# A change to a kernel

A Trainium2 kernel in raw Bass. Each change is traced through the code before it is run; then its result is given, and at the end why.

## The inputs

The reference program's inputs, by name, type and shape:

~~~text
x: float32 [128, 64, 384]
adj: float32 [128, 64, 64]
L0_gnn_Wl: float32 [2, 384, 384]
L0_gnn_bl: float32 [2, 384]
L0_gnn_Ws: float32 [2, 384, 384]
L0_gnn_bs: float32 [2, 384]
L0_gnn_Wr: float32 [2, 384, 384]
L0_gnn_br: float32 [2, 384]
L0_gnn_ln_w: float32 [2, 384]
L0_gnn_ln_b: float32 [2, 384]
L1_gnn_W_left: float32 [384, 384]
L1_gnn_b_left: float32 [384]
L1_gnn_W_self: float32 [384, 384]
L1_gnn_b_self: float32 [384]
L1_gnn_W_right: float32 [384, 384]
L1_gnn_b_right: float32 [384]
L1_gnn_gamma: float32 [384]
L1_gnn_beta: float32 [384]
~~~

## The kernel

This version passes the check below. Parts that the changes do not touch are left out, as marked.

~~~python
import concourse.bass as bass
from concourse import mybir
from contextlib import ExitStack
F32 = mybir.dt.float32
F32R = mybir.dt.float32r
ALU = mybir.AluOpType
ACT = mybir.ActivationFunctionType
AX = mybir.AxisListType
P = 128
NODES = 64
D = 384
CH = D // P
DX = D + 2
TILES = 64
PAIRS = TILES // 2
PHASES = 3
STEPS = PHASES * PAIRS
SCALE = float(D) ** -0.5
LN_EPS = 1e-5
GNN_EPS = 1e-12
GUARD = 1e-10
WARM_UP = 3
HI, LO = 0, 1
LEFT, RIGHT, SELF = 0, 1, 2
ROW_GAMMA, ROW_BETA, ROW_LEFT, ROW_RIGHT, ROW_SELF = range(5)
PIECES = 3 * CH
Q = 32
QUARTERS = P // Q
RUN = 2 * CH * Q
PASSES = ((HI, HI), (HI, LO), (LO, HI))
HALVES = (slice(0, NODES), slice(NODES, P))
class Step:
    def __init__(self, phase, half, parity):
        self.half, self.parity = half, parity
        self.n = 2 * half + parity
        self.phase = self.n // PAIRS if isinstance(half, int) else phase
        self.g = self.n - PAIRS * self.phase
        self.bounded = self.phase != 1
        self.normal = self.n - (PAIRS if self.phase == 2 else 0)
    def before_bounded(self):
        return self.normal if self.bounded else PAIRS
    def ahead(self, k):
        parity = self.parity + k
        return Step(self.phase, self.half + parity // 2, parity % 2)
    def exists(self):
        return not isinstance(self.n, int) or 0 <= self.n < STEPS
    def tile(self, k):
        return 2 * self.n + k
    def slot(self, k):
        return bass.ds(2 * self.g + k, 1)
def at_least(eng, sem, value):
    if not isinstance(value, int) or value > 0:
        eng.wait_ge(sem, value)
PIECES_IN = {1: 2, PAIRS - 4: 1, PAIRS - 3: 2, PAIRS - 2: 2, PAIRS - 1: 2}
def pieces_of(s):
    if not isinstance(s.n, int) or s.phase + 1 == PHASES or s.g not in PIECES_IN:
        return []
    first = sum(count for g, count in PIECES_IN.items() if g < s.g)
    return [(s.phase + 1, first + i) for i in range(PIECES_IN[s.g])]
# ... lines 60 to 67 left out
        for half in (last - 1, last):
            body(Step(phase, half, 0))
            body(Step(phase, half, 1))
def adj_gnn_program(nc, x, adj, weights, vectors, identity, triangles, out):
    x_pairs = x.rearrange("(g k p) d -> g p k d", k=2, p=P)
    out_pairs = out.rearrange("(g k p) d -> g p k d", k=2, p=P)
    squares = nc.dram_tensor("squares", (2, P, QUARTERS, RUN), F32, kind="Internal").ap()
    ctx = ExitStack()
    with ctx:
        def sb(name, shape, dt=F32):
            return ctx.enter_context(nc.sbuf_tensor(name, shape, dt))
        def bank(name):
            return ctx.enter_context(nc.psum_tensor(name, [P, 512], F32))
        def sem(name):
            return ctx.enter_context(nc.semaphore(name))
# ... lines 83 to 87 left out
        tri = sb("tri", [P, 5, NODES])
# ... lines 89 to 91 left out
        side_parts = sb("side_parts", [P, 2, 2, DX], F32R)
        score = sb("score", [P, 2, NODES])
        edge = sb("edge", [P, 2, NODES])
        cross = sb("cross", [P, 2, P], F32R)
        own_edge = sb("own_edge", [P, 2, NODES])
        edge_block = sb("edge_block", [P, 2, 2, P])
        attn_t = sb("attn_t", [P, 2, 2, 2, P], F32R)
        adj_in = sb("adj_in", [P, 2, NODES])
        context = sb("context", [P, 2, D])
        row_max = sb("row_max", [P, 2])
        total = sb("total", [P, 2, 2])
        diag = sb("diag", [P, 2, 2])
        den = sb("den", [P, 2])
# ... lines 105 to 115 left out
        minus_half, ln_eps, gate = scalars[:, 0:2], scalars[:, 2:4], scalars[:, 4:8]
        ident = ident_r[:, :].bitcast(F32)
        first_raw = rows[:, TILES - PIECES:TILES]
        side_bank = [[bank("left_bank0"), bank("left_bank1")], [bank("right_bank0"), bank("right_bank1")]]
        context_bank = [bank("context_bank0"), bank("context_bank1")]
        score_bank = bank("score_bank")
        edge_bank = bank("edge_bank")
        first_bank = [edge_bank, score_bank]
        scores4 = score_bank[:, :].rearrange("p (k a j) -> p k a j", k=2, a=2)
        source = nodes[:, :].rearrange("p (k d) -> p k d", k=2)
        source_blocks = nodes[:, :].rearrange("p (n q y) -> p q n y", q=QUARTERS, y=Q)
        moved = nodes[:, :].rearrange("p (a e) -> p a e", a=QUARTERS)
# ... lines 128 to 135 left out
        adj_arrived = sem("adj_arrived")
# ... lines 137 to 160 left out
        cross_turned = sem("cross_turned")
        score_summed = sem("score_summed")
        max_done = sem("max_done")
        shift_done = sem("shift_done")
        exp_done = sem("exp_done")
        edge_done = sem("edge_done")
        own_done = sem("own_done")
        diag_done = sem("diag_done")
        den_done = sem("den_done")
        den_sq_done = sem("den_sq_done")
        blocks_placed = sem("blocks_placed")
        edges_moved = sem("edges_moved")
        attn_hi = sem("attn_hi")
        attn_lo = sem("attn_lo")
        side_product = [sem("left_product"), sem("right_product")]
# ... lines 176 to 182 left out
        context_product = sem("context_product")
# ... lines 184 to 190 left out
        def vector_row(phase, v, extra=0):
            return vector_rows[:, phase % 2, v * D:(v + 1) * D + extra]
        def node_rows(s, part):
            return node_t[:, s.parity, :, :, part].rearrange("p k c (a r) -> p (k c) a r", r=Q)
        def piece_part(phase, i, part):
            return weight[:, phase % 2, i // CH, i % CH, part]
        block = ctx.enter_context(nc.Block())
        @block.sync
        def _(sp):
            def load_x(s):
                at_least(sp, in_stats_done, 2 * s.n - 2)
                sp.dma_start(rows[:, bass.ds(2 * s.g, 2), :],
                             x_pairs[bass.ds(s.g, 1)].rearrange("g p k d -> p (g k) d")).then_inc(x_in[s.parity], 16)
            def load_residual(s):
                at_least(sp, post_done, s.tile(0) - 2)
                sp.dma_start(rows[:, bass.ds(2 * s.g, 2), :],
                             x_pairs[bass.ds(s.g, 1)].rearrange("g p k d -> p (g k) d")).then_inc(residual_in[s.parity], 16)
            def load_adj(s):
                at_least(sp, edge_done, s.n)
                sp.dma_start(adj_in[:, :, :], adj[int(s.bounded), :, bass.ds(2 * s.g, 2), :]).then_inc(adj_arrived, 16)
            def load_piece(phase, i):
                n = (phase - 1) * PIECES + i
                at_least(sp, piece_lo, n - 1)
                sp.dma_start(piece[:, n % 2], weights[phase, i]).then_inc(piece_in[n % 2], 16)
            def load_bias_rows(phase):
                if phase > 1:
                    for side in (LEFT, RIGHT):
                        sp.wait_ge(side_seeded[side], 2 * PAIRS * (phase - 1))
                    sp.wait_ge(self_seeded, 2 * PAIRS * (phase - 1))
                sp.dma_start(vector_rows[:, phase % 2, ROW_LEFT * D:(ROW_SELF + 1) * D].rearrange("p (v d) -> p v d", d=D),
                             vectors[phase, ROW_LEFT:ROW_SELF + 1].partition_broadcast(P)).then_inc(bias_rows_in[phase % 2], 16)
            def load_norm_rows(phase):
                if phase > 1:
                    sp.wait_ge(post_done, 2 * PAIRS * (phase - 1))
                sp.dma_start(vector_rows[:, phase % 2, ROW_GAMMA * D:(ROW_BETA + 1) * D].rearrange("p (v d) -> p v d", d=D),
                             vectors[phase, ROW_GAMMA:ROW_BETA + 1].partition_broadcast(P)).then_inc(norm_rows_in[phase % 2], 16)
            def store(s):
                at_least(sp, post_done, s.tile(2))
                sp.dma_start(out_pairs[bass.ds(s.g, 1)].rearrange("g p k d -> p (g k) d"), rows[:, bass.ds(2 * s.g, 2), :])\
                  .then_inc(out_written[s.parity], 16)
            def write_squares(s):
                sp.dma_start(squares[s.parity], turned[:, :, :]).then_inc(squares_out, 16)
            def read_squares(s):
                for q in range(QUARTERS):
                    sp.dma_start(moved[q * Q:(q + 1) * Q], squares[s.parity].rearrange("(a y) q e -> q y a e", y=Q)[q])\
                      .then_inc(nodes_in, 16)
            def body(s):
                prev, nxt, after, third, fourth = s.ahead(-1), s.ahead(1), s.ahead(2), s.ahead(3), s.ahead(4)
                if fourth.exists() and fourth.phase == 0:
                    load_x(fourth)
                if nxt.exists():
                    load_adj(nxt)
                for phase, i in pieces_of(s):
                    load_piece(phase, i)
                if s.phase == 1:
                    load_residual(s)
                if isinstance(s.n, int) and s.g == PAIRS - 3 and s.phase + 1 < PHASES:
                    load_bias_rows(s.phase + 1)
                    load_norm_rows(s.phase + 1)
                if third.exists():
                    sp.wait_ge(nodes_turned, third.n - 1)
                elif after.exists():
                    sp.wait_ge(node_lo, after.n)
                    sp.wait_ge(squares_out, 16 * (after.n - 1))
                if after.exists():
                    read_squares(after)
                if third.exists():
                    write_squares(third)
                if prev.exists() and prev.phase == 2:
                    store(prev)
            def load_first(w):
                sp.dma_start(first_raw[:, w * CH:(w + 1) * CH], weights[0, w * CH:(w + 1) * CH].rearrange("c p e -> p c e"))\
                  .then_inc(first_in[w], 16)
            def load_first_bias(w):
                sp.dma_start(vector_row(0, ROW_LEFT + w), vectors[0, ROW_LEFT + w].partition_broadcast(P)).then_inc(first_bias_in[w], 16)
# ... lines 266 to 271 left out
            load_adj(Step(0, 0, 0))
            sp.dma_start(tri[:, :, :], triangles).then_inc(triangles_in, 16)
            load_first(SELF)
            load_first_bias(SELF)
# ... lines 276 to 282 left out
            for k in range(2):
                sp.wait_ge(post_done, final.tile(k) + 1)
                sp.dma_start(out_pairs[final.g, :, k], rows[:, 2 * final.g + k]).then_inc(out_written[final.parity], 16)
            sp.wait_ge(out_written[0], 16 * PAIRS // 2)
            sp.wait_ge(out_written[1], 16 * (PAIRS // 2 + 1))
        @block.tensor
        def _(pe):
            def transpose_first(s):
                at_least(pe, score_summed, 2 * s.n)
                for k in range(2):
                    pe.wait_ge(source_ready, s.tile(k) + 1)
                    for c in range(CH):
                        mm = nc.tensor.transpose(first_bank[k][:, c * P:(c + 1) * P], source[:, k, c * P:(c + 1) * P], ident)
                    mm.then_inc(first_moved, 1)
            def scores(s):
                pe.wait_ge(node_hi, s.n + 1)
                pe.wait_ge(node_lo, s.n + 1)
                at_least(pe, score_summed, 2 * s.n)
                for k in range(2):
                    for c in range(CH):
                        t = node_t[:, s.parity, k, c].rearrange("p a r -> p (a r)")
                        mm = nc.tensor.matmul(score_bank[:, k * 256:(k + 1) * 256], t[:, 0:P], t,
                                              start=(k == 0 and c == 0), stop=(c == CH - 1), skip_group_check=True)
                mm.then_inc(scored, 1)
            def turn_cross(s):
                pe.wait_ge(cross_copied, s.n + 1)
                for k in range(2):
                    mm = nc.tensor.matmul(score_bank[:, k * 256:k * 256 + P], cross[:, k], ident_r[:, :],
                                          start=False, stop=True, skip_group_check=True)
                mm.then_inc(cross_turned, 1)
            def edges_ready(s):
                pe.wait_ge(blocks_placed, s.n + 1)
                pe.wait_ge(attn_lo, s.n)
            def transpose_edges(s, k, ul):
                at = (2 * k + ul) * P
                mm = nc.tensor.transpose(edge_bank[:, at:at + P], edge_block[:, k, ul], ident)
                if (k, ul) == (1, 1):
                    mm.then_inc(edges_moved, 1)
            def project(s, k, w, bank, done, edges=False):
                for c in range(CH):
                    for a, b in PASSES:
                        mm = nc.tensor.matmul(bank[:, 0:D], node_t[:, s.parity, k, c, a], weight[:, s.phase % 2, w, c, b],
                                              start=False, stop=(c, a) == (CH - 1, LO), skip_group_check=True)
                        if (c, a) == (CH - 1, LO):
                            mm.then_inc(done, 1)
                        if edges and c < 2 and a == HI:
                            transpose_edges(s, c, b)
            def weights_split(s, k, w):
                if isinstance(s.n, int) and s.g == 0 and k == 0:
                    if s.phase == 0:
                        pe.wait_ge(first_lo[w], CH)
                    else:
                        pe.wait_ge(piece_lo, (s.phase - 1) * PIECES + (w + 1) * CH)
            def project_side(s, k, side, edges=False):
                pe.wait_ge(node_hi, s.n + 1)
                pe.wait_ge(node_lo, s.n + 1)
                pe.wait_ge(side_seeded[side], s.tile(k) + 1)
                weights_split(s, k, side)
                if edges:
                    edges_ready(s)
                project(s, k, side, side_bank[side][k], side_product[side], edges=edges)
            def project_self(s, k):
                pe.wait_ge(self_seeded, s.tile(k) + 1)
                weights_split(s, k, SELF)
                project(s, k, SELF, context_bank[k], self_product)
            def weigh(s, k):
                pe.wait_ge(attn_hi, s.n + 1)
                pe.wait_ge(attn_lo, s.n + 1)
                pe.wait_ge(self_scaled, s.tile(k) + 1)
                for side in (RIGHT, LEFT):
                    triangle = 1 - side if s.bounded else side
                    pe.wait_ge(side_hi[side], s.tile(k) + 1)
                    pe.wait_ge(side_lo[side], s.tile(k) + 1)
                    for a, b in PASSES:
                        mm = nc.tensor.matmul(context_bank[k][:, 0:DX], attn_t[:, a, k, triangle], side_parts[:, side, b],
                                              start=False, stop=(side == LEFT and a == LO), skip_group_check=True)
                mm.then_inc(context_product, 1)
            def body(s):
                prev, nxt = s.ahead(-1), s.ahead(1)
                project_side(s, 0, RIGHT)
                if prev.exists():
                    weigh(prev, 1)
                project_side(s, 0, LEFT, edges=not s.bounded)
                if isinstance(s.n, int) and s.n == 0:
                    transpose_first(nxt)
                project_self(s, 0)
                if nxt.exists():
                    scores(nxt)
                project_side(s, 1, RIGHT)
                if nxt.exists():
                    turn_cross(nxt)
                weigh(s, 0)
                project_side(s, 1, LEFT)
                project_self(s, 1)
            def open_bank(bank):
                return nc.tensor.matmul(bank[:, :], edge_block[:, 0, 0],
                                        edge_block[:, :, :, :].rearrange("p k u r -> p (k u r)"), start=True, stop=True)
            pe.wait_ge(consts_set, 1)
            for k in range(2):
                open_bank(side_bank[RIGHT][k])
                open_bank(side_bank[LEFT][k])
                mm = open_bank(context_bank[k])
            mm.then_inc(banks_open, 1)
            pe.wait_ge(ident_rounded, 1)
            start = Step(0, 0, 0)
            transpose_first(start)
# ... lines 389 to 394 left out
        def _(act):
            def fill_source(s, k):
                if isinstance(s.n, int) and s.n in (1, 2):
                    act.wait_ge(first_moved, 2 * s.n)
                elif isinstance(s.n, int) and s.n == 3:
                    act.wait_ge(nodes_turned, 1)
                elif not isinstance(s.n, int) or s.n > 3:
                    act.wait_ge(node_lo, s.n - 1)
                if s.phase == 1:
                    nc.scalar.activation(source[:, k:k + 1], rows[:, s.slot(k)], ACT.Relu).then_inc(source_ready, 1)
                else:
                    act.wait_ge(in_shift_done, s.normal + 1)
                    nc.scalar.activation(source[:, k:k + 1], rows[:, s.slot(k)], ACT.Relu, bias=in_shift[:, k:k + 1],
                                         scale=in_rstd[:, k:k + 1]).then_inc(source_ready, 1)
            def split_nodes(s):
                act.wait_ge(nodes_in, 16 * QUARTERS * (s.n - 1))
                nc.scalar.activation(node_rows(s, HI), moved_rows, ACT.Copy).then_inc(node_hi, 1)
            def split_first_nodes(s):
                for k in range(2):
                    act.wait_ge(first_moved, s.tile(k) + 1)
                    nc.scalar.activation(node_t[:, s.parity, k, :, HI], first_bank[k][:, 0:D].rearrange("p (c r) -> p c r", c=CH), ACT.Copy)\
                      .then_inc(first_rounded if k == 0 else node_hi, 1)
            def copy_cross(s):
                act.wait_ge(scored, s.n + 1)
                at_least(act, score_summed, 2 * s.n)
                nc.scalar.activation(cross[:, :, :], scores4[:, :, 1, :], ACT.Copy).then_inc(cross_copied, 1)
            def exponentials(s):
                if s.bounded:
                    act.wait_ge(score_summed, 2 * s.n + 2)
                else:
                    act.wait_ge(shift_done, s.n + 1 - PAIRS)
                at_least(act, den_done, s.tile(0) - 2)
                for k in range(2):
                    nc.scalar.activation(score[:, k], score[:, k], ACT.Exp, scale=SCALE,
                                         accum_out=total[:, s.parity, k:k + 1]).then_inc(exp_done, 1)
            def split_edges(s):
                if s.bounded:
                    act.wait_ge(blocks_placed, s.n + 1)
                    at_least(act, context_product, s.tile(0))
                    blocks = edge_block[:, :, :, :].rearrange("p k u r -> p (k u r)")
                else:
                    act.wait_ge(edges_moved, s.n + 1 - PAIRS)
                    blocks = edge_bank[:, :]
                nc.scalar.activation(attn_t[:, HI].rearrange("p k u r -> p (k u r)"), blocks, ACT.Copy).then_inc(attn_hi, 1)
            def bias_row_here(s, k, w):
                if isinstance(s.n, int) and s.g == 0 and k == 0:
                    act.wait_ge(first_bias_in[w] if s.phase == 0 else bias_rows_in[s.phase % 2], 16)
            def seed_side(s, k, side):
                bias_row_here(s, k, side)
                at_least(act, side_lo[side], s.tile(k) - 1)
                nc.scalar.activation(side_bank[side][k][:, 0:D], vector_row(s.phase, ROW_LEFT + side), ACT.Copy)\
                  .then_inc(side_seeded[side], 1)
            def split_side(s, k, side):
                act.wait_ge(side_product[side], s.tile(k) + 1)
                at_least(act, context_product, s.tile(k))
                nc.scalar.activation(side_parts[:, side, HI, 0:D], side_bank[side][k][:, 0:D], ACT.Copy).then_inc(side_hi[side], 1)
            def seed_self(s, k):
                bias_row_here(s, k, SELF)
                at_least(act, centred, s.tile(k) - 1)
                nc.scalar.activation(context_bank[k][:, 0:DX], vector_row(s.phase, ROW_SELF, 2), ACT.Copy)\
                  .then_inc(self_seeded, 1)
            def scale_self(s, k):
                act.wait_ge(self_product, s.tile(k) + 1)
                act.wait_ge(diag_done, s.n + 1)
                nc.scalar.activation(context_bank[k][:, 0:DX], context_bank[k][:, 0:DX], ACT.Identity,
                                     scale=diag[:, s.parity, k:k + 1]).then_inc(self_scaled, 1)
            def split_piece(phase, i):
                n = (phase - 1) * PIECES + i
                act.wait_ge(piece_in[n % 2], 16 * (n // 2 + 1))
                nc.scalar.activation(piece_part(phase, i, HI), piece[:, n % 2], ACT.Copy).then_inc(piece_hi, 1)
            def split_first(w):
                act.wait_ge(first_in[w], 16)
                for i in range(w * CH, (w + 1) * CH):
                    nc.scalar.activation(piece_part(0, i, HI), first_raw[:, i], ACT.Copy).then_inc(first_hi[w], 1)
            def first_step(s):
                nxt, second, third = s.ahead(1), s.ahead(2), s.ahead(3)
# ... lines 471 to 490 left out
            def body(s):
                if isinstance(s.n, int) and s.n == 0:
                    return first_step(s)
                nxt, third = s.ahead(1), s.ahead(3)
                pieces = pieces_of(s)
                if nxt.exists():
                    split_nodes(nxt)
                split_side(s, 0, RIGHT)
                seed_self(s, 0)
                if third.exists():
                    fill_source(third, 0)
                    fill_source(third, 1)
                if s.bounded:
                    split_edges(s)
                split_side(s, 0, LEFT)
                if not s.bounded:
                    split_edges(s)
                seed_side(s, 1, RIGHT)
                scale_self(s, 0)
                if nxt.exists():
                    copy_cross(nxt)
                seed_side(s, 1, LEFT)
                if len(pieces) > 0:
                    split_piece(*pieces[0])
                split_side(s, 1, RIGHT)
                seed_self(s, 1)
                if nxt.exists():
                    exponentials(nxt)
                    seed_side(nxt, 0, RIGHT)
                split_side(s, 1, LEFT)
                if len(pieces) > 1:
                    split_piece(*pieces[1])
                if nxt.exists():
                    seed_side(nxt, 0, LEFT)
                scale_self(s, 1)
            act.wait_ge(identity_in, 16)
            nc.scalar.activation(ident_r[:, :], context[:, 0, 0:P], ACT.Copy).then_inc(ident_rounded, 1)
            start = Step(0, 0, 0)
            fill_source(start, 0)
            fill_source(start, 1)
            split_first_nodes(start)
            act.wait_ge(banks_open, 1)
            seed_side(start, 0, RIGHT)
            split_first(RIGHT)
# ... lines 535 to 543 left out
        def _(dve):
            def input_stats(s, k):
                if s.phase == 0:
                    dve.wait_ge(x_in[s.parity], 16 * (s.half + 1))
                at_least(dve, in_rstd_done, s.normal)
                nc.vector.bn_stats(in_stats[:, k], rows[:, s.slot(k)]).then_inc(in_stats_raw, 1)
            def gather_input(s, k):
                dve.wait_ge(in_stats_raw, 2 * s.normal + k + 1)
                nc.vector.memset(gate[:, k:k + 1], 0.0)
                nc.vector.bn_aggr(in_moments[:, k], in_stats[:, k]).then_inc(in_stats_done, 1)
            def input_shift(s):
                dve.wait_ge(in_rstd_done, s.normal + 1)
                at_least(dve, source_ready, s.tile(0))
                nc.vector.scalar_tensor_tensor(in_shift[:, :], in_moments[:, :, 0], -1.0, in_rstd[:, :],
                                               ALU.mult, ALU.mult).then_inc(in_shift_done, 1)
            def turn_nodes(s):
                dve.wait_ge(source_ready, s.tile(2))
                at_least(dve, squares_out, 16 * (s.n - 2))
                nc.vector.transpose(turned[:, :, :], source_blocks).then_inc(nodes_turned, 1)
            def split_nodes(s):
                dve.wait_ge(node_hi, s.n + 1)
                nc.vector.tensor_tensor(node_rows(s, LO), moved_rows, node_rows(s, HI).bitcast(F32), ALU.subtract).then_inc(node_lo, 1)
            def split_first_nodes(s):
                for k in range(2):
# ... lines 568 to 571 left out
                    mm = nc.vector.tensor_tensor(node_t[:, s.parity, k, :, LO],
                                                 first_bank[k][:, 0:D].rearrange("p (c r) -> p c r", c=CH),
                                                 node_t[:, s.parity, k, :, HI].bitcast(F32), ALU.subtract)
                mm.then_inc(node_lo, 1)
            def sum_scores(s):
                dve.wait_ge(cross_turned, s.n + 1)
                for h, half in enumerate(HALVES):
                    nc.vector.tensor_tensor(score[half], scores4[half, :, 0, h * NODES:(h + 1) * NODES],
                                            cross[half, :, h * NODES:(h + 1) * NODES].bitcast(F32),
                                            ALU.add).then_inc(score_summed, 1)
            def row_maximum(s):
                dve.wait_ge(score_summed, 2 * s.n + 2)
                nc.vector.tensor_reduce(row_max[:, :], score[:, :, :], op=ALU.max, axis=AX.X).then_inc(max_done, 1)
            def shift_scores(s):
                dve.wait_ge(max_done, s.n + 1 - PAIRS)
                nc.vector.tensor_tensor(score[:, :, :], score[:, :, :],
                                        row_max[:, :].unsqueeze(2).to_broadcast([P, 2, NODES]),
                                        ALU.subtract).then_inc(shift_done, 1)
            def mask_edges(s):
                dve.wait_ge(exp_done, 2 * s.n + 2)
                dve.wait_ge(adj_arrived, 16 * (s.n + 1))
                at_least(dve, blocks_placed, s.n)
                at_least(dve, own_done, s.n)
                nc.vector.tensor_tensor(edge[:, :, :], score[:, :, :], adj_in[:, :, :], ALU.mult).then_inc(edge_done, 1)
            def denominator(s, k):
                dve.wait_ge(context_product, s.tile(k) + 1)
                dve.wait_ge(exp_done, 2 * s.n + 2)
                at_least(dve, den_sq_done, s.n)
                nc.vector.scalar_tensor_tensor(den[:, k:k + 1], total[:, s.parity, k:k + 1], GUARD, context_bank[k][:, D:D + 1],
                                               ALU.mult, ALU.add).then_inc(den_done, 1)
            def diagonal(s):
                dve.wait_ge(own_done, s.n + 1)
                nc.vector.tensor_reduce(diag[:, s.parity], own_edge[:, :, :], op=ALU.add, axis=AX.X).then_inc(diag_done, 1)
            def squared_denominator(s):
                dve.wait_ge(den_done, s.tile(2))
                at_least(dve, spread_done, s.n)
                nc.vector.tensor_tensor(den_sq[:, :], den[:, :], den[:, :], ALU.mult).then_inc(den_sq_done, 1)
            def split_first(w):
                for i in range(CH):
                    dve.wait_ge(first_hi[w], i + 1)
                    nc.vector.tensor_tensor(piece_part(0, w * CH + i, LO), first_raw[:, w * CH + i],
                                            piece_part(0, w * CH + i, HI).bitcast(F32), ALU.subtract).then_inc(first_lo[w], 1)
            def split_edges(s):
                dve.wait_ge(attn_hi, s.n + 1)
                blocks = edge_block[:, :, :, :].rearrange("p k u r -> p (k u r)") if s.bounded else edge_bank[:, :]
                nc.vector.tensor_tensor(attn_t[:, LO].rearrange("p k u r -> p (k u r)"), blocks,
                                        attn_t[:, HI].rearrange("p k u r -> p (k u r)").bitcast(F32),
                                        ALU.subtract).then_inc(attn_lo, 1)
            def split_side(s, k, side):
                dve.wait_ge(side_hi[side], s.tile(k) + 1)
                nc.vector.tensor_tensor(side_parts[:, side, LO, 0:D], side_bank[side][k][:, 0:D],
                                        side_parts[:, side, HI, 0:D].bitcast(F32), ALU.subtract).then_inc(side_lo[side], 1)
            def context_stats(s, k):
                dve.wait_ge(context_product, s.tile(k) + 1)
                nc.vector.bn_stats(stats[:, k], context_bank[k][:, 0:D]).then_inc(stats_done, 1)
            def gather_moments(s, k):
                dve.wait_ge(stats_done, s.tile(k) + 1)
                nc.vector.memset(gate[:, 2 + k:3 + k], 0.0)
                nc.vector.bn_aggr(moments[:, k], stats[:, k]).then_inc(moments_done, 1)
            def spreads(s):
                dve.wait_ge(moments_done, s.tile(2))
                dve.wait_ge(den_sq_done, s.n + 1)
                nc.vector.scalar_tensor_tensor(spread[:, :], den_sq[:, :], GNN_EPS, moments[:, :, 1],
                                               ALU.mult, ALU.add).then_inc(spread_done, 1)
            def centre(s, k):
                if isinstance(s.n, int) and s.g == 0:
                    dve.wait_ge(norm_rows_in[s.phase % 2], 16 * (s.phase // 2 + 1))
                dve.wait_ge(moments_done, s.tile(k) + 1)
                at_least(dve, post_done, s.tile(k) - 1)
                nc.vector.scalar_tensor_tensor(context[:, k], context_bank[k][:, 0:D], moments[:, k, 0:1],
                                               vector_row(s.phase, ROW_GAMMA),
                                               ALU.subtract, ALU.mult).then_inc(centred, 1)
            def norm(s, k):
                dve.wait_ge(rstd_done, s.n + 1)
                dve.wait_ge(centred, s.tile(k) + 1)
                to, done = (rows[:, s.slot(k)], post_done) if s.phase == 0 else (context[:, k:k + 1], normed)
                nc.vector.scalar_tensor_tensor(to, context[:, k:k + 1], rstd[:, k:k + 1],
                                               vector_row(s.phase, ROW_BETA).unsqueeze(1),
                                               ALU.mult, ALU.add).then_inc(done, 1)
            def residual(s, k):
                dve.wait_ge(normed, s.tile(k) + 1 - 2 * PAIRS)
                if s.phase == 1:
                    dve.wait_ge(residual_in[s.parity], 16 * (s.half + 1 - PAIRS // 2))
                nc.vector.scalar_tensor_tensor(rows[:, s.slot(k)], context[:, k:k + 1], 0.0, rows[:, s.slot(k)], ALU.max, ALU.add).then_inc(post_done, 1)
            def gather_stats(s):
                for k in range(2):
                    input_stats(s, k)
                    gather_input(s, k)
# ... lines 660 to 682 left out
            def body(s):
                if isinstance(s.n, int) and s.n == 0:
                    return first_step(s)
                prev, nxt, third, fourth = s.ahead(-1), s.ahead(1), s.ahead(3), s.ahead(4)
                diagonal(s)
                if nxt.exists():
                    split_nodes(nxt)
                if prev.exists():
                    context_stats(prev, 1)
                    denominator(prev, 1)
                split_side(s, 0, RIGHT)
                if prev.exists():
                    gather_moments(prev, 1)
                    squared_denominator(prev)
                    spreads(prev)
                if third.exists():
                    turn_nodes(third)
                split_side(s, 0, LEFT)
                split_edges(s)
                if prev.exists():
                    centre(prev, 1)
                if fourth.exists() and fourth.bounded:
                    input_stats(fourth, 0)
                    input_stats(fourth, 1)
                if prev.exists():
                    norm(prev, 0)
                if nxt.exists():
                    sum_scores(nxt)
                if nxt.exists() and not nxt.bounded:
                    row_maximum(nxt)
                    shift_scores(nxt)
                if fourth.exists() and fourth.bounded:
                    gather_input(fourth, 0)
                    gather_input(fourth, 1)
                if prev.exists() and prev.phase > 0:
                    residual(prev, 0)
                split_side(s, 1, RIGHT)
                if prev.exists():
                    norm(prev, 1)
                context_stats(s, 0)
                denominator(s, 0)
                if nxt.exists():
                    mask_edges(nxt)
                gather_moments(s, 0)
                if fourth.exists() and fourth.bounded:
                    input_shift(fourth)
                if prev.exists() and prev.phase > 0:
                    residual(prev, 1)
                centre(s, 0)
                split_side(s, 1, LEFT)
            start = Step(0, 0, 0)
            nc.vector.memset(edge_block[:, :, :, :], 0.0)
            nc.vector.memset(side_parts[:, :, HI, D:D + 1].bitcast(F32), 1.0)
            nc.vector.memset(side_parts[:, :, LO, D:D + 1].bitcast(F32), 0.0)
            nc.vector.memset(side_parts[:, :, :, D + 1:DX].bitcast(F32), 0.0)
            nc.vector.memset(vector_rows[:, :, 5 * D + 1:5 * D + 2], 0.0)
# ... lines 739 to 763 left out
        def _(pool):
            def input_rstd(s):
                pool.wait_ge(in_stats_done, 2 * s.normal + 2)
                at_least(pool, source_ready, s.tile(0))
                nc.gpsimd.tensor_tensor(in_spread[:, :], in_moments[:, :, 1], ln_eps[:, :], ALU.add).then_inc(in_spread_done, 1)
                pool.wait_ge(in_spread_done, s.normal + 1)
                nc.gpsimd.tensor_tensor(in_rstd[:, :], in_spread[:, :], minus_half[:, :], ALU.pow).then_inc(in_rstd_done, 1)
            def output_rstd(s):
                pool.wait_ge(spread_done, s.n + 1)
                nc.gpsimd.tensor_tensor(rstd[:, :], spread[:, :], minus_half[:, :], ALU.pow).then_inc(rstd_done, 1)
            def place_edges(s):
                pool.wait_ge(edge_done, s.n + 1)
                at_least(pool, diag_done, s.n)
                nc.gpsimd.tensor_tensor(own_edge[:, :, :], edge[:, :, :], tri[:, 4:5, :].to_broadcast([P, 2, NODES]), ALU.mult)\
                  .then_inc(own_done, 1)
                if s.ahead(-1).bounded:
                    at_least(pool, attn_lo, s.n)
                else:
                    pool.wait_ge(edges_moved, s.n - PAIRS)
                nc.gpsimd.tensor_tensor(edge_block[:, :, :, :].rearrange("p k u (h j) -> p k (u h) j", h=2),
                                        edge[:, :, :].unsqueeze(2).to_broadcast([P, 2, 4, NODES]),
                                        tri[:, 0:4, :].unsqueeze(1).to_broadcast([P, 2, 4, NODES]), ALU.mult).then_inc(blocks_placed, 1)
            def split_piece(phase, i):
                n = (phase - 1) * PIECES + i
                pool.wait_ge(piece_hi, n + 1)
                nc.gpsimd.tensor_tensor(piece_part(phase, i, LO), piece[:, n % 2], piece_part(phase, i, HI).bitcast(F32),
                                        ALU.subtract).then_inc(piece_lo, 1)
            def first_step(s):
                input_rstd(s.ahead(2))
                input_rstd(s.ahead(3))
                place_edges(s.ahead(1))
                input_rstd(s.ahead(4))
            def body(s):
                if isinstance(s.n, int) and s.n == 0:
                    return first_step(s)
                prev, nxt, fourth = s.ahead(-1), s.ahead(1), s.ahead(4)
                pieces = pieces_of(s)
                if prev.exists():
                    output_rstd(prev)
                if fourth.exists() and fourth.bounded:
                    input_rstd(fourth)
                if len(pieces) > 0:
                    split_piece(*pieces[0])
                if len(pieces) > 1:
                    split_piece(*pieces[1])
                if nxt.exists():
                    place_edges(nxt)
            pool.wait_ge(consts_set, 1)
            start = Step(0, 0, 0)
            input_rstd(start)
            input_rstd(start.ahead(1))
            pool.wait_ge(triangles_in, 16)
            place_edges(start)
            walk(pool, body)
            output_rstd(Step(2, STEPS // 2 - 1, 1))
def kernel(**inputs):
# ... lines 820 to 822 left out
    given = {name: np.asarray(value) for name, value in inputs.items()}
    def layer(kind, name):
        return [given["L0_gnn_" + kind[0]][0], given["L0_gnn_" + kind[0]][1], given["L1_gnn_" + kind[1]]][name]
# ... lines 826 to 831 left out
    triangles = [np.stack(t, axis=1) for t in ([below.T, empty, below, empty, own], [empty, below.T, empty, below, own])]
    arrays = {
        "x": np.ascontiguousarray(given["x"].reshape(TILES * P, D)),
        "adj": np.ascontiguousarray(np.stack([given["adj"], given["adj"].transpose(0, 2, 1)])
                                    .reshape(2, TILES, P, NODES).transpose(0, 2, 1, 3)),
        "weights": np.ascontiguousarray(np.stack([np.stack([m.T.reshape(CH, P, D) for m in ms]) for ms in matrices])
                                        .reshape(PHASES, 3 * CH, P, D)),
        "vectors": np.ascontiguousarray(np.stack([np.stack(r) for r in rows])),
# ... lines 840 to 843 left out
    aps = [nc.dram_tensor(name, a.shape, mybir.dt.from_np(a.dtype), kind="ExternalInput").ap() for name, a in arrays.items()]
    out = nc.dram_tensor("out", (TILES * P, D), F32, kind="ExternalOutput").ap()
# ... lines 846 to 849 left out
~~~

## The check

Each version is built for the chip and then run in the instruction-level simulator with its race detector on. The run must end, and the outputs must be finite and agree with the reference within bounds. A version can fail by a data race, a semaphore race, a deadlock, NaN or inf, wrong values, a read of memory that it has not written, or a refusal by the build. The simulator fills memory that was never written with NaN and refuses most reads of bytes that still belong to an earlier tile. The race detector takes semaphore waits and drains, with what follows from them, as order. Queue order serves between TensorE's matmuls and transposes, except in the row-tile case below; on another engine it does not order a compute instruction's write after an earlier compute instruction's read, whatever the distance. It also counts as data races, when nothing orders them, two engines on one PSUM bank and 32-partition quadrant, reads included; two matmuls from different row tiles of one tiling mode into one bank and quadrant; and two Pool instructions in which different Q7 cores both read or both write the same 16 partitions, the cores being counted from each operand's start partition. A wait on an engine's compute instruction covers its earlier compute instructions. Most reads of SBUF or PSUM bytes last written under another tensor's name are refused, padding included.

## Change 1, to the kernel above

~~~diff
--- before.py
+++ after.py
@@ -98,7 +98,10 @@
         attn_t = sb("attn_t", [P, 2, 2, 2, P], F32R)
         adj_in = sb("adj_in", [P, 2, NODES])
         context = sb("context", [P, 2, D])
-        row_max = sb("row_max", [P, 2])
+        row_max = sb("row_max", [P, 2], F32R)
+        max_bias = sb("max_bias", [P, 2])
+        max_diag = sb("max_diag", [P, 2, NODES], F32R)
+        same_graph = sb("same_graph", [P, P], F32R)
         total = sb("total", [P, 2, 2])
         diag = sb("diag", [P, 2, 2])
         den = sb("den", [P, 2])
@@ -121,6 +124,8 @@
         score_bank = bank("score_bank")
         edge_bank = bank("edge_bank")
         first_bank = [edge_bank, score_bank]
+        max_rows = edge_bank[:, 0:2 * NODES].rearrange("p (k i) -> p k i", k=2)
+        score_copy = cross[:, :, 0:NODES]
         scores4 = score_bank[:, :].rearrange("p (k a j) -> p k a j", k=2, a=2)
         source = nodes[:, :].rearrange("p (k d) -> p k d", k=2)
         source_blocks = nodes[:, :].rearrange("p (n q y) -> p q n y", q=QUARTERS, y=Q)
@@ -161,6 +166,10 @@
         cross_turned = sem("cross_turned")
         score_summed = sem("score_summed")
         max_done = sem("max_done")
+        max_placed = sem("max_placed")
+        max_bias_done = sem("max_bias_done")
+        max_spread = sem("max_spread")
+        total_done = sem("total_done")
         shift_done = sem("shift_done")
         exp_done = sem("exp_done")
         edge_done = sem("edge_done")
@@ -169,7 +178,6 @@
         den_done = sem("den_done")
         den_sq_done = sem("den_sq_done")
         blocks_placed = sem("blocks_placed")
-        edges_moved = sem("edges_moved")
         attn_hi = sem("attn_hi")
         attn_lo = sem("attn_lo")
         side_product = [sem("left_product"), sem("right_product")]
@@ -207,7 +215,7 @@
                              x_pairs[bass.ds(s.g, 1)].rearrange("g p k d -> p (g k) d")).then_inc(residual_in[s.parity], 16)
             def load_adj(s):
                 at_least(sp, edge_done, s.n)
-                sp.dma_start(adj_in[:, :, :], adj[int(s.bounded), :, bass.ds(2 * s.g, 2), :]).then_inc(adj_arrived, 16)
+                sp.dma_start(adj_in[:, :, :], adj[:, bass.ds(2 * s.g, 2), :]).then_inc(adj_arrived, 16)
             def load_piece(phase, i):
                 n = (phase - 1) * PIECES + i
                 at_least(sp, piece_lo, n - 1)
@@ -310,37 +318,31 @@
                     mm = nc.tensor.matmul(score_bank[:, k * 256:k * 256 + P], cross[:, k], ident_r[:, :],
                                           start=False, stop=True, skip_group_check=True)
                 mm.then_inc(cross_turned, 1)
-            def edges_ready(s):
-                pe.wait_ge(blocks_placed, s.n + 1)
-                pe.wait_ge(attn_lo, s.n)
-            def transpose_edges(s, k, ul):
-                at = (2 * k + ul) * P
-                mm = nc.tensor.transpose(edge_bank[:, at:at + P], edge_block[:, k, ul], ident)
-                if (k, ul) == (1, 1):
-                    mm.then_inc(edges_moved, 1)
-            def project(s, k, w, bank, done, edges=False):
+            def spread_max(s):
+                pe.wait_ge(max_placed, s.n + 1 - PAIRS)
+                nc.tensor.matmul(edge_bank[:, 0:2 * NODES], same_graph[:, :], max_diag[:, :, :].rearrange("p k i -> p (k i)"),
+                                 start=True, stop=True).then_inc(max_spread, 1)
+            def project(s, k, w, bank, done, within=None):
                 for c in range(CH):
+                    if c == CH - 1 and within is not None:
+                        within()
                     for a, b in PASSES:
                         mm = nc.tensor.matmul(bank[:, 0:D], node_t[:, s.parity, k, c, a], weight[:, s.phase % 2, w, c, b],
                                               start=False, stop=(c, a) == (CH - 1, LO), skip_group_check=True)
                         if (c, a) == (CH - 1, LO):
                             mm.then_inc(done, 1)
-                        if edges and c < 2 and a == HI:
-                            transpose_edges(s, c, b)
             def weights_split(s, k, w):
                 if isinstance(s.n, int) and s.g == 0 and k == 0:
                     if s.phase == 0:
                         pe.wait_ge(first_lo[w], CH)
                     else:
                         pe.wait_ge(piece_lo, (s.phase - 1) * PIECES + (w + 1) * CH)
-            def project_side(s, k, side, edges=False):
+            def project_side(s, k, side, within=None):
                 pe.wait_ge(node_hi, s.n + 1)
                 pe.wait_ge(node_lo, s.n + 1)
                 pe.wait_ge(side_seeded[side], s.tile(k) + 1)
                 weights_split(s, k, side)
-                if edges:
-                    edges_ready(s)
-                project(s, k, side, side_bank[side][k], side_product[side], edges=edges)
+                project(s, k, side, side_bank[side][k], side_product[side], within=within)
             def project_self(s, k):
                 pe.wait_ge(self_seeded, s.tile(k) + 1)
                 weights_split(s, k, SELF)
@@ -350,11 +352,10 @@
                 pe.wait_ge(attn_lo, s.n + 1)
                 pe.wait_ge(self_scaled, s.tile(k) + 1)
                 for side in (RIGHT, LEFT):
-                    triangle = 1 - side if s.bounded else side
                     pe.wait_ge(side_hi[side], s.tile(k) + 1)
                     pe.wait_ge(side_lo[side], s.tile(k) + 1)
                     for a, b in PASSES:
-                        mm = nc.tensor.matmul(context_bank[k][:, 0:DX], attn_t[:, a, k, triangle], side_parts[:, side, b],
+                        mm = nc.tensor.matmul(context_bank[k][:, 0:DX], attn_t[:, a, k, 1 - side], side_parts[:, side, b],
                                               start=False, stop=(side == LEFT and a == LO), skip_group_check=True)
                 mm.then_inc(context_product, 1)
             def body(s):
@@ -362,7 +363,7 @@
                 project_side(s, 0, RIGHT)
                 if prev.exists():
                     weigh(prev, 1)
-                project_side(s, 0, LEFT, edges=not s.bounded)
+                project_side(s, 0, LEFT)
                 if isinstance(s.n, int) and s.n == 0:
                     transpose_first(nxt)
                 project_self(s, 0)
@@ -372,7 +373,7 @@
                 if nxt.exists():
                     turn_cross(nxt)
                 weigh(s, 0)
-                project_side(s, 1, LEFT)
+                project_side(s, 1, LEFT, within=(lambda: spread_max(nxt)) if nxt.exists() and not nxt.bounded else None)
                 project_self(s, 1)
             def open_bank(bank):
                 return nc.tensor.matmul(bank[:, :], edge_block[:, 0, 0],
@@ -418,24 +419,27 @@
                 act.wait_ge(scored, s.n + 1)
                 at_least(act, score_summed, 2 * s.n)
                 nc.scalar.activation(cross[:, :, :], scores4[:, :, 1, :], ACT.Copy).then_inc(cross_copied, 1)
+            def totals(s):
+                act.wait_ge(max_bias_done, s.n + 1 - PAIRS)
+                act.wait_ge(den_done, s.tile(0) - 2)
+                for k in range(2):
+                    nc.scalar.activation(score_copy[:, k], score[:, k], ACT.Exp, bias=max_bias[:, k:k + 1], scale=SCALE,
+                                         accum_out=total[:, s.parity, k:k + 1]).then_inc(total_done, 1)
             def exponentials(s):
-                if s.bounded:
-                    act.wait_ge(score_summed, 2 * s.n + 2)
-                else:
+                if not s.bounded:
                     act.wait_ge(shift_done, s.n + 1 - PAIRS)
+                    nc.scalar.activation(score[:, :, :], score[:, :, :], ACT.Exp, scale=SCALE).then_inc(exp_done, 2)
+                    return
+                act.wait_ge(score_summed, 2 * s.n + 2)
                 at_least(act, den_done, s.tile(0) - 2)
                 for k in range(2):
                     nc.scalar.activation(score[:, k], score[:, k], ACT.Exp, scale=SCALE,
                                          accum_out=total[:, s.parity, k:k + 1]).then_inc(exp_done, 1)
             def split_edges(s):
-                if s.bounded:
-                    act.wait_ge(blocks_placed, s.n + 1)
-                    at_least(act, context_product, s.tile(0))
-                    blocks = edge_block[:, :, :, :].rearrange("p k u r -> p (k u r)")
-                else:
-                    act.wait_ge(edges_moved, s.n + 1 - PAIRS)
-                    blocks = edge_bank[:, :]
-                nc.scalar.activation(attn_t[:, HI].rearrange("p k u r -> p (k u r)"), blocks, ACT.Copy).then_inc(attn_hi, 1)
+                act.wait_ge(blocks_placed, s.n + 1)
+                at_least(act, context_product, s.tile(0))
+                nc.scalar.activation(attn_t[:, HI].rearrange("p k u r -> p (k u r)"), edge_block[:, :, :, :].rearrange("p k u r -> p (k u r)"),
+                                     ACT.Copy).then_inc(attn_hi, 1)
             def bias_row_here(s, k, w):
                 if isinstance(s.n, int) and s.g == 0 and k == 0:
                     act.wait_ge(first_bias_in[w] if s.phase == 0 else bias_rows_in[s.phase % 2], 16)
@@ -514,10 +518,15 @@
                     split_piece(*pieces[0])
                 split_side(s, 1, RIGHT)
                 seed_self(s, 1)
-                if nxt.exists():
+                if nxt.exists() and nxt.bounded:
                     exponentials(nxt)
+                if nxt.exists() and not nxt.bounded:
+                    totals(nxt)
+                if nxt.exists():
                     seed_side(nxt, 0, RIGHT)
                 split_side(s, 1, LEFT)
+                if nxt.exists() and not nxt.bounded:
+                    exponentials(nxt)
                 if len(pieces) > 1:
                     split_piece(*pieces[1])
                 if nxt.exists():
@@ -582,11 +591,16 @@
             def row_maximum(s):
                 dve.wait_ge(score_summed, 2 * s.n + 2)
                 nc.vector.tensor_reduce(row_max[:, :], score[:, :, :], op=ALU.max, axis=AX.X).then_inc(max_done, 1)
+            def place_max(s):
+                dve.wait_ge(max_done, s.n + 1 - PAIRS)
+                nc.vector.tensor_tensor(max_diag[:, :, :], tri[:, 4:5, :].to_broadcast([P, 2, NODES]),
+                                        row_max[:, :].bitcast(F32).unsqueeze(2).to_broadcast([P, 2, NODES]), ALU.mult).then_inc(max_placed, 1)
+                nc.vector.scalar_tensor_tensor(max_bias[:, :], row_max[:, :].bitcast(F32), 2 * SCALE, minus_half[:, :],
+                                               ALU.mult, ALU.mult).then_inc(max_bias_done, 1)
             def shift_scores(s):
-                dve.wait_ge(max_done, s.n + 1 - PAIRS)
-                nc.vector.tensor_tensor(score[:, :, :], score[:, :, :],
-                                        row_max[:, :].unsqueeze(2).to_broadcast([P, 2, NODES]),
-                                        ALU.subtract).then_inc(shift_done, 1)
+                dve.wait_ge(max_spread, s.n + 1 - PAIRS)
+                dve.wait_ge(total_done, 2 * (s.n + 1 - PAIRS))
+                nc.vector.tensor_tensor(score[:, :, :], score[:, :, :], max_rows, ALU.subtract).then_inc(shift_done, 1)
             def mask_edges(s):
                 dve.wait_ge(exp_done, 2 * s.n + 2)
                 dve.wait_ge(adj_arrived, 16 * (s.n + 1))
@@ -613,8 +627,8 @@
                                             piece_part(0, w * CH + i, HI).bitcast(F32), ALU.subtract).then_inc(first_lo[w], 1)
             def split_edges(s):
                 dve.wait_ge(attn_hi, s.n + 1)
-                blocks = edge_block[:, :, :, :].rearrange("p k u r -> p (k u r)") if s.bounded else edge_bank[:, :]
-                nc.vector.tensor_tensor(attn_t[:, LO].rearrange("p k u r -> p (k u r)"), blocks,
+                nc.vector.tensor_tensor(attn_t[:, LO].rearrange("p k u r -> p (k u r)"),
+                                        edge_block[:, :, :, :].rearrange("p k u r -> p (k u r)"),
                                         attn_t[:, HI].rearrange("p k u r -> p (k u r)").bitcast(F32),
                                         ALU.subtract).then_inc(attn_lo, 1)
             def split_side(s, k, side):
@@ -710,7 +724,7 @@
                     sum_scores(nxt)
                 if nxt.exists() and not nxt.bounded:
                     row_maximum(nxt)
-                    shift_scores(nxt)
+                    place_max(nxt)
                 if fourth.exists() and fourth.bounded:
                     gather_input(fourth, 0)
                     gather_input(fourth, 1)
@@ -721,17 +735,24 @@
                     norm(prev, 1)
                 context_stats(s, 0)
                 denominator(s, 0)
-                if nxt.exists():
+                if nxt.exists() and nxt.bounded:
                     mask_edges(nxt)
                 gather_moments(s, 0)
                 if fourth.exists() and fourth.bounded:
                     input_shift(fourth)
+                if nxt.exists() and not nxt.bounded:
+                    shift_scores(nxt)
                 if prev.exists() and prev.phase > 0:
                     residual(prev, 1)
                 centre(s, 0)
+                if nxt.exists() and not nxt.bounded:
+                    mask_edges(nxt)
                 split_side(s, 1, LEFT)
             start = Step(0, 0, 0)
             nc.vector.memset(edge_block[:, :, :, :], 0.0)
+            for h, half in enumerate(HALVES):
+                nc.vector.memset(same_graph[half, half].bitcast(F32), 1.0)
+                nc.vector.memset(same_graph[half, HALVES[1 - h]].bitcast(F32), 0.0)
             nc.vector.memset(side_parts[:, :, HI, D:D + 1].bitcast(F32), 1.0)
             nc.vector.memset(side_parts[:, :, LO, D:D + 1].bitcast(F32), 0.0)
             nc.vector.memset(side_parts[:, :, :, D + 1:DX].bitcast(F32), 0.0)
@@ -776,10 +797,7 @@
                 at_least(pool, diag_done, s.n)
                 nc.gpsimd.tensor_tensor(own_edge[:, :, :], edge[:, :, :], tri[:, 4:5, :].to_broadcast([P, 2, NODES]), ALU.mult)\
                   .then_inc(own_done, 1)
-                if s.ahead(-1).bounded:
-                    at_least(pool, attn_lo, s.n)
-                else:
-                    pool.wait_ge(edges_moved, s.n - PAIRS)
+                at_least(pool, attn_lo, s.n)
                 nc.gpsimd.tensor_tensor(edge_block[:, :, :, :].rearrange("p k u (h j) -> p k (u h) j", h=2),
                                         edge[:, :, :].unsqueeze(2).to_broadcast([P, 2, 4, NODES]),
                                         tri[:, 0:4, :].unsqueeze(1).to_broadcast([P, 2, 4, NODES]), ALU.mult).then_inc(blocks_placed, 1)
@@ -832,8 +850,7 @@
     triangles = [np.stack(t, axis=1) for t in ([below.T, empty, below, empty, own], [empty, below.T, empty, below, own])]
     arrays = {
         "x": np.ascontiguousarray(given["x"].reshape(TILES * P, D)),
-        "adj": np.ascontiguousarray(np.stack([given["adj"], given["adj"].transpose(0, 2, 1)])
-                                    .reshape(2, TILES, P, NODES).transpose(0, 2, 1, 3)),
+        "adj": np.ascontiguousarray(given["adj"].transpose(0, 2, 1).reshape(TILES, P, NODES).transpose(1, 0, 2)),
         "weights": np.ascontiguousarray(np.stack([np.stack([m.T.reshape(CH, P, D) for m in ms]) for ms in matrices])
                                         .reshape(PHASES, 3 * CH, P, D)),
         "vectors": np.ascontiguousarray(np.stack([np.stack(r) for r in rows])),
~~~

### Trace

**Step 1. The hunks in order.**
- Buffers: `row_max` becomes F32R; `max_bias`, `max_diag`, `same_graph` are new.
- Views: `max_rows` is columns 0:128 of `edge_bank`; `score_copy` is columns 0:64 of `cross` per k.
- Semaphores: `max_placed`, `max_bias_done`, `max_spread`, `total_done` in; `edges_moved` out.
- SP: `load_adj` indexes a three-axis `adj`.
- PE: edge transposes and `edges_ready` go; `spread_max` is inserted before c=2 of `project_side(s, 1, LEFT)`; `weigh` always uses `1 - side`.
- ACT: `totals` is added; unbounded `exponentials` is one instruction with `exp_done` +2, after `split_side(s, 1, LEFT)`; `split_edges` always reads `edge_block`.
- DVE: `place_max`; `shift_scores` reads `max_rows`; unbounded `mask_edges` moves later; `same_graph` memsets.
- Pool: `place_edges` always waits `attn_lo`.
- Host: `adj` holds only the transposed copy.

**Step 2. Values.** Is the transposed softmax right? Output p, column (k,i) of `spread_max` is the sum over q of `same_graph[q,p] * max_diag[q,k,i]`. `max_diag` is `tri` row 4 (`own`) times `row_max[q,k]`; with `own` used as the diagonal mask, only q in p's half with local index i survives, giving the maximum of row i. The score is `hi·hi + crossᵀ + cross`, symmetric up to rounding, so `exp(score[p,i] - max[i])` is the transposed attention directly. Bounded steps already used that orientation: adjacency index 1, triangle `1 - side`, no transposes. The new `adj` is that index 1 laid out as [128, 64, 64], and `adj[:, bass.ds(2 * s.g, 2), :]` gives [128, 2, 64].

**Step 3. Totals.** `max_bias` = max × 2·SCALE × (-0.5) = -SCALE·max. Row p's accumulator is then the sum of exp(SCALE·(score - max[p])), as before. The F32R rounding of `row_max` is shared by the bias and by `max_diag`, and the total only enters multiplied by `GUARD`. Rounding a maximum barely changes the exponent range.

**Step 4. Step numbers, first trip s.n=31, nxt.n=32.** DVE: `sum_scores(32)`, `row_maximum` (max_done 1), `place_max` waits 1, giving `max_placed` 1 and `max_bias_done` 1. PE waits `max_placed` 33-32=1. ACT `totals` waits `max_bias_done` 1 and `den_done` 62: denominators through step 30, the last being `denominator(prev,1)` early in this DVE body. `shift_scores` waits `max_spread` 1 and `total_done` 2. `exponentials` waits `shift_done` 1 and takes `exp_done` from 64 to 66; `mask_edges(32)` waits 66. Middle, nxt 48: 17, 17, 34, `exp_done` 98. Last, nxt 63: 32, 32, 64, `exp_done` 128. At s=63 the bounded path wants 130 for step 64, which its two single increments give.

**Step 5. Deadlock?** PE inside LEFT of tile 1 waits for `place_max`. DVE reaches that after `sum_scores(nxt)`, which needs `turn_cross(nxt)`, already earlier on PE. ACT reaches `totals` after `split_side(s,1,RIGHT)` (RIGHT product also earlier on PE). DVE `shift_scores` follows `denominator(s,0)`, needing `weigh(s,0)`, again before LEFT. ACT `split_side(s,1,LEFT)` needs the LEFT product, available after `spread_max`, and precedes `exponentials`, so DVE's `mask_edges` then `split_side(s,1,LEFT)` both get their inputs. Pool's `place_edges(nxt)` is last in its body and `output_rstd(s)` is in the next. No cycle appears.

**Step 6. `cross` reuse.** `totals` overwrites columns read by PE `turn_cross` and DVE `sum_scores`. `max_bias_done` comes after `sum_scores` on DVE, which itself waited `cross_turned`, so both reads are covered. Does the next `copy_cross` write after `totals` with order? PE waits `side_seeded` from `seed_side(nxt,0,RIGHT)`, issued after `totals`, before `scores`; `copy_cross` waits `scored`. The path ACT to PE to ACT closes it.

**Step 7. Reuse on DVE, where queue order does not cover a write after a read.** `row_max`: its two readers feed `max_placed` → `spread_max` → `max_spread`, and `max_bias_done` → `totals` → `total_done`; both are awaited in `shift_scores` before the next reduce. The same waits protect `max_diag` and `max_bias`. `score`: `totals` reads are ahead of the shift through `total_done`. `mask_edges` reads `score`, and the next `sum_scores` writes it; between them `diagonal` waits `own_done`, which Pool raises after `edge_done`. This one holds despite the later mask.

**Step 8. `edge_bank`.** The next `spread_max` waits a `max_placed` raised after the previous `shift_scores`, so PE's write and DVE's read of the bank are ordered. The first-step users of the bank are thirty steps back. `spread_max` starts its own bank with `start=True`; the Trainium skill's PSUM page limits that clearing to the output's bank and written quadrants, so the open side accumulation is untouched.

**Step 9. Removed waits.** `edges_moved` guarded `edge_block` against transposes that no longer exist. The remaining readers are ACT and DVE `split_edges`; `attn_lo` follows `attn_hi`, so Pool's wait on `attn_lo` s.n covers both. `attn_t` HI is guarded by `context_product` 2n, i.e. `weigh(prev,1)`; LO inherits this through `attn_hi`.

**Step 10. Operands and first writes.** `shift_scores` has one PSUM input. `same_graph` gets four memsets covering 128×128, ahead of `max_placed`. `tri` reaches DVE through Pool's `triangles_in` wait and `own_done`; Pool's `consts_set` wait carries `minus_half` likewise. F32R `max_diag` and `same_graph` match as matmul operands. `tensor_reduce` into F32R is a maximum, not a sum. `exp_done` by 2 on a compute instruction: the skill's overview states compute semaphores go up by 1, without describing a refusal; this remains a residual doubt.

**Step 11. Space.** Growth is 512+512+8=1032 B. Shapes inferred from use give about 210,736 B for the large buffers before; 211,768 after, against about 208 KiB. Roughly 1,200 B remain for small statistics of perhaps 300 to 750 B. It is tight but appears to fit; several allocations are not printed, so this is not exact. `walk` and `first_step` are also partly unseen.

**Step 12. Weighing.** No fault was established. The riskiest new access is `score_copy` over `cross`, closed by `act.wait_ge(max_bias_done, s.n + 1 - PAIRS)` and the `side_seeded` chain. The remaining doubts are space and the builder's view of the +2 increment and F32R reduce. The forecast is a pass.

Verdict before the run: it passes the check (chance of passing: 80 in 100).

### Result

The version passed the check. It also gave the right result on a Trainium2 chip.

## Why change 1 passed

A near version failed with a data race:

~~~text
RaceCondition: Single-core race (core 0)
WRITE(same_graph) without proper synchronization with prior op WRITE(same_graph) which is DVE instruction #2, but this WRITE is only synchronized with DVE instructions through #0.
Prior Instruction I-4770 : DVE Memset out=[dt.float32@same_graph_set:[[128, 128], [1, 128]]] mode=Const constant=0 
Current Instruction I-4771 : DVE Memset out=[dt.float32@same_graph_set:[[128, 64], [1, 64]]] mode=Const constant=1065353216 
~~~

From that version to this one:

~~~diff
--- before.py
+++ after.py
@@ -751,7 +751,7 @@
             start = Step(0, 0, 0)
             nc.vector.memset(edge_block[:, :, :, :], 0.0)
-            nc.vector.memset(same_graph[:, :].bitcast(F32), 0.0)
-            for half in HALVES:
+            for h, half in enumerate(HALVES):
                 nc.vector.memset(same_graph[half, half].bitcast(F32), 1.0)
+                nc.vector.memset(same_graph[half, HALVES[1 - h]].bitcast(F32), 0.0)
             nc.vector.memset(side_parts[:, :, HI, D:D + 1].bitcast(F32), 1.0)
             nc.vector.memset(side_parts[:, :, LO, D:D + 1].bitcast(F32), 0.0)
~~~

The new constant `same_graph` is built by four `nc.vector.memset` calls with no wait between them. Each row half gets 1.0 in `same_graph[half, half]` and 0.0 in `same_graph[half, HALVES[1 - h]]`. These four 64×64 blocks are disjoint and cover the 128×128 tensor once, so no write needs ordering after another. PE reads the tensor only after `max_placed`, raised by a later DVE instruction; by the check's rule, that wait covers the earlier memsets.

The near version first cleared `same_graph[:, :]` and then wrote 1.0 over each diagonal block. The message names the pair: a memset of `[[128, 128], [1, 128]]` with constant 0, DVE instruction #2, then one of `[[128, 64], [1, 64]]` with constant 1065353216, the bits of 1.0, synchronized only through #0. The line `nc.vector.memset(same_graph[half, HALVES[1 - h]].bitcast(F32), 0.0)` replaces the full clear and removes that overlap.

The deciding rule comes from the message: issue order on DVE did not order a write after the write to the same bytes issued just before it. The Trainium skill's VectorE page reports a same-engine read-after-write without a semaphore as stale; it does not state the write-after-write case. The near version on a chip: not run. The changed version also gave the right result on a Trainium2 chip.

The trace in hindsight. The forecast was right. One sentence of step 9 is false: "The remaining readers are ACT and DVE `split_edges`" leaves out PE's `open_bank`, which reads `edge_block` at the start. It does no harm, since Pool's first `place_edges` waits `edge_done`, whose chain through `exp_done`, `score_summed` and `cross_turned` runs back to a later PE instruction. Step 10 came nearest the deciding place: "four memsets covering 128×128, ahead of `max_placed`" is true, but covers only the reads. It did not ask whether the memsets overlap one another. Step 12 instead named `score_copy` as the riskiest access; its closure in step 6 holds. Step 4's counts recompute, as does step 11: 512+512+8=1032, 211,768, and about 1,200 bytes left. The build settles the doubts about space, the `exp_done` increment of 2 and the F32R reduce. Step 11's 300 to 750 bytes were a guess, and step 10's `minus_half` and step 8's early `edge_bank` users rested on left-out lines.

To carry over. When a change adds a constant built by several writes on one VectorE queue, check that the writes are disjoint, or that a semaphore wait or an explicit drain separates overlapping ones, besides checking that the first read waits for them all.
